# A change to a kernel

A Trainium2 kernel in Tile for eight cores. Each change is traced through the code before it is run; then its result is given, and at the end why.

## The inputs

From the reference program:

~~~python
kernel_name = 'mk_conv_preact_d2_conv_nhwc384_r2_5b3025'
~~~

The reference program's inputs, by name, type and shape, before any split over the cores:

~~~text
x: bfloat16 [16, 56, 56, 192]
L0_conv_A: bfloat16 [192, 192]
L0_conv_Bm: bfloat16 [192, 192]
L0_conv_Cm: bfloat16 [192, 192]
L0_conv_ln1_w: bfloat16 [192]
L0_conv_ln1_b: bfloat16 [192]
L0_conv_ln2_w: bfloat16 [192]
L0_conv_ln2_b: bfloat16 [192]
L0_conv_W1: bfloat16 [192, 768]
L0_conv_b1: bfloat16 [768]
L0_conv_W2: bfloat16 [768, 192]
L0_conv_b2: bfloat16 [192]
L1_conv_qkv_w: bfloat16 [576, 192]
L1_conv_qkv_b: bfloat16 [576]
L1_conv_proj_w: bfloat16 [192, 192]
L1_conv_proj_b: bfloat16 [192]
L1_conv_rpb_table: bfloat16 [169, 12]
~~~

## The kernel

This version passes the check below. Lines that stand in the diff are not repeated here, as marked.

~~~python
import numpy as np
import ml_dtypes
import concourse.bass as bass
import concourse.tile as tile
from concourse import mybir
from concourse.libnrt import PhysicalAddress, get_dma_mask_from_physical, logical_to_physical_core_id
BF = mybir.dt.bfloat16
F32 = mybir.dt.float32
AF = mybir.ActivationFunctionType
OP = mybir.AluOpType
PSUM = bass.MemoryType.PSUM
NT = 49
D = 192
SCALE = 0.25
def input_shard_spec():
    return {"x": (("core_a", "core_b", "hbm"), None, None, None)}
def _np_consts():
    c = {}
    b16 = ml_dtypes.bfloat16
    c["ident"] = np.eye(128, dtype=np.float32).astype(b16)
    perm = np.zeros((128, 4, 128), np.float32)
    for ay in range(2):
        for ax in range(2):
            for img in range(2):
                for wy in range(8):
                    for wx in range(8):
                        k = img * 64 + wy * 8 + wx
                        j = img * 64 + ((wy - ay) % 8) * 8 + ((wx - ax) % 8)
                        perm[k, ay * 2 + ax, j] = 1
    c["perm"] = perm.astype(b16)
    ind = np.zeros((128, 2), np.float32)
    ind[:64, 0] = 1
    ind[64:, 1] = 1
    c["ind"] = ind.astype(b16)
    g = np.zeros((96, 96), np.float32)
    for i in range(96):
        g[i, (i // 6) * 6:(i // 6) * 6 + 6] = 1.0 / (6 * 3136)
    c["g6"] = g
    oh = np.zeros((2, 85, 49, 64), np.float32)
    for n in range(49):
        for m in range(49):
# ... lines 42 to 68 stand in the diff
    cd = {k: nc.inline_tensor(v, name="kc_" + k) for k, v in consts.items()}
    x = ins["x"]
    from contextlib import ExitStack
    with ExitStack() as ctx:
# ... lines 73 to 79 stand in the diff
            t = cp.tile(shape, dt, name=name)
            (eng or nc.scalar).dma_start(t[:], src)
            return t
        ident = cload("ident", [128, 128], BF, cd["ident"][:, :])
        perm = cload("perm", [128, 4, 128], BF, cd["perm"][:, :, :])
        ind = cload("ind", [128, 2], BF, cd["ind"][:, :])
        g6 = cload("g6", [96, 96], F32, cd["g6"][:, :])
        A_s = cload("A_s", [96, 2, D], BF, ins["L0_conv_A"][:, :].rearrange("(h p) m -> p h m", h=2))
        C_s = cload("C_s", [96, 2, D], BF, ins["L0_conv_Cm"][:, :].rearrange("(h p) m -> p h m", h=2))
        W2_s = cload("W2_s", [128, 6, D], BF, ins["L0_conv_W2"][:, :].rearrange("(k p) m -> p k m", p=128))
        B_r = cload("B_r", [96, 2, D], BF, ins["L0_conv_Bm"][:, :].rearrange("(h p) m -> p h m", h=2))
        W1_r = cload("W1_r", [96, 2, 768], BF, ins["L0_conv_W1"][:, :].rearrange("(h p) m -> p h m", h=2))
        lnp = cp.tile([96, 4, 2], BF, name="lnp")
        for i, n in enumerate(("L0_conv_ln1_w", "L0_conv_ln1_b", "L0_conv_ln2_w", "L0_conv_ln2_b")):
            nc.scalar.dma_start(lnp[:, i, :], ins[n][:].rearrange("(h p) -> p h", h=2))
        rows = cp.tile([97, 768 + 576 + D], BF, name="rows")
        nc.scalar.dma_start(rows[96:97, 0:768], ins["L0_conv_b1"][:].rearrange("(o n) -> o n", o=1))
        nc.scalar.dma_start(rows[96:97, 768:768 + 576], ins["L1_conv_qkv_b"][:].rearrange("(o n) -> o n", o=1))
        nc.scalar.dma_start(rows[96:97, 1344:1344 + D], ins["L1_conv_proj_b"][:].rearrange("(o n) -> o n", o=1))
        b2bc = cp.tile([128, D], BF, name="b2bc")
        nc.scalar.dma_start(b2bc[:], ins["L0_conv_b2"][:].rearrange("(o n) -> o n", o=1).broadcast_to([128, D]))
        qkvr = cload("qkvr", [96, 6, D], BF, ins["L1_conv_qkv_w"][:, :].rearrange("(k p) m -> p k m", p=96))
        pwr = cload("pwr", [96, 2, D], BF, ins["L1_conv_proj_w"][:, :].rearrange("(k p) m -> p k m", p=96))
        tab = cp.tile([85, 2, 12], BF, name="tab")
# ... lines 104 to 123 stand in the diff
            gp = pp.tile([96, 2, 2, 2], F32, name="gnp", tag="tr")
            nc.tensor.matmul(gp[:].rearrange("p a b c -> p (a b c)"), g6[:], ss[:].rearrange("p a b c -> p (a b c)"),
                             start=True, stop=True)
            me = sp.tile([96, 2, 2, 2], F32, name="gnm")
            nc.vector.tensor_copy(me[:], gp[:])
            var = sp.tile([96, 2, 2], F32, name="gnv")
            nc.vector.tensor_tensor(var[:], me[:, :, 0, :], me[:, :, 0, :], op=OP.mult)
            nc.vector.tensor_tensor(var[:], me[:, :, 1, :], var[:], op=OP.subtract)
            nc.vector.tensor_scalar(var[:], var[:], 0.0, 1e-5, op0=OP.max, op1=OP.add)
            nc.gpsimd.tensor_tensor(dst[:, :, 0, :], var[:], eps5[:96, 0:4].rearrange("p (a b) -> p a b", a=2), op=OP.pow)
            nc.vector.scalar_tensor_tensor(dst[:, :, 1, :], me[:, :, 0, :], -1.0, dst[:, :, 0, :], op0=OP.mult, op1=OP.mult)
        with ExitStack() as c1:
            big = c1.enter_context(tc.tile_pool(name="big", bufs=1))
            pp = c1.enter_context(tc.tile_pool(name="pp", bufs=1, space=PSUM))
            X = big.tile([128, NT, D], BF, name="X")
            X2 = big.tile([128, NT, D], BF, name="X2")
            G = big.tile([128, NT, D], BF, name="G")
            xv = x[:, :, :, :].rearrange("i (wy ty) (wx tx) c -> (i wy) wx ty (tx c)", ty=7, tx=7)
            for ty in range(7):
                nc.sync.dma_start(X[:, ty * 7:(ty + 1) * 7, :].rearrange("p t c -> p (t c)"), xv[:, :, ty, :])
            with tc.tile_pool(name="prep", bufs=1) as prep:
                lnz = prep.tile([96, 2, 2, 97], BF, name="lnz")
                nc.vector.memset(lnz[:], 0.0)
                for h in range(2):
                    nc.vector.tensor_copy(lnz[:, 0, h, 96:97], lnp[:, 1, h:h + 1])
                    nc.vector.tensor_copy(lnz[:, 1, h, 96:97], lnp[:, 3, h:h + 1])
                lnw = prep.tile([96, 4, 2], F32, name="lnw")
                nc.vector.tensor_copy(lnw[:], lnp[:])
                pb = pp.tile([97, D], F32, name="pb", tag="tr")
                for h in range(2):
                    nc.vector.tensor_scalar(Bs[:96, h, :], B_r[:, h, :], lnw[:, 0, h:h + 1], None, op0=OP.mult)
                    nc.vector.tensor_scalar(W1s[:96, h, :], W1_r[:, h, :], lnw[:, 2, h:h + 1], None, op0=OP.mult)
                    nc.tensor.matmul(pb[:], lnz[:, 0, h, :], B_r[:, h, :], start=h == 0, stop=h == 1)
                nc.vector.tensor_copy(Bs[96:97, 0, :], pb[96:97, :])
                for q in range(2):
                    pb2 = pp.tile([97, 384], F32, name="pb2", tag="f1", bufs=2)
                    for h in range(2):
                        nc.tensor.matmul(pb2[:], lnz[:, 1, h, :], W1_r[:, h, q * 384:(q + 1) * 384], start=h == 0, stop=h == 1)
                    nc.vector.tensor_tensor(W1s[96:97, 0, q * 384:(q + 1) * 384], pb2[96:97, :], rows[96:97, q * 384:(q + 1) * 384], op=OP.add)
                for h in range(2):
                    pt = pp.tile([96, 6, 96], BF, name="pt", tag="tr")
                    for k in range(6):
                        nc.tensor.transpose(pt[:, k, :], qkvr[:, k, h * 96:(h + 1) * 96], ident[:96, :96])
                    nc.vector.tensor_copy(WT[:, h, :], pt[:].rearrange("p a b -> p (a b)"))
                    pt2 = pp.tile([96, 2, 96], BF, name="pt2", tag="tr")
                    for k in range(2):
                        nc.tensor.transpose(pt2[:, k, :], pwr[:, k, h * 96:(h + 1) * 96], ident[:96, :96])
                    nc.vector.tensor_copy(Wp[:96, h, :], pt2[:].rearrange("p a b -> p (a b)"))
# ... lines 172 to 179 stand in the diff
                    for k in range(2):
                        kk = 85 if k == 0 else 84
                        for n in range(nn):
                            nc.tensor.matmul(pbs[0:64, n, :], oh[:kk, k, n0 + n, :], tab[:kk, k, :],
# ... lines 184 to 204 stand in the diff
                    sq = gp1.tile([128, 7, D], BF, name="sq")
                    xs = X[:, ty * 7:(ty + 1) * 7, :]
                    nc.scalar.activation(sq[:, 0:4, :], xs[:, 0:4, :], AF.Square)
                    nc.vector.tensor_tensor(sq[:, 4:7, :], xs[:, 4:7, :], xs[:, 4:7, :], op=OP.mult)
                    for tx in range(7):
                        for h in range(2):
                            first = ty == 0 and tx == 0 and h == 0
                            last = ty == 6 and tx == 6
                            nc.tensor.matmul(st[:, h, 0, :], xs[:, tx, h * 96:(h + 1) * 96], ind[:], start=first, stop=last, skip_group_check=True)
                            nc.tensor.matmul(st[:, h, 1, :], sq[:, tx, h * 96:(h + 1) * 96], ind[:], start=False, stop=last, skip_group_check=True)
                rs = gp1.tile([96, 2, 2, 2], F32, name="rs1")
                gn_finish(pp, gp1, st, rs)
                rb = gp1.tile([96, 2, 2, 2, 64], BF, name="rb")
                for h in range(2):
                    nc.vector.tensor_copy(rb[:, h], rs[:, h].unsqueeze(3).broadcast_to([96, 2, 2, 64]))
                RSp = pp.tile([128, 2, D], F32, name="RSp", tag="tr")
                for k in range(2):
                    for h in range(2):
                        nc.tensor.matmul(RSp[:, k, h * 96:(h + 1) * 96], rb[:, h, k].rearrange("p a b -> p (a b)"), ident[:96, :96],
                                         start=(k == 0 and h == 0), stop=(k == 1 and h == 1), skip_group_check=True)
                RS = big.tile([128, 2, D], BF, name="RS")
                nc.vector.tensor_copy(RS[:], RSp[:])
            groups = [list(range(g, min(g + 4, NT))) for g in range(0, NT, 4)]
            wk = c1.enter_context(tc.tile_pool(name="wk", bufs=2))
            st2 = pp.tile([96, 2, 2, 2], F32, name="st2", tag="st")
            zTs, hTs, xrs, yTs = {}, {}, {}, {}
            hprev = [None]
            def ln_stats(src, ts, n, tag):
                bs = wk.tile([128, 4, 6], F32, name="bs" + tag)
                for i in range(n):
                    nc.vector.bn_stats(bs[:, i, :], src[:, ts + i, :])
                mv = wk.tile([128, 4, 4], F32, name="mv" + tag)
                bsv = bs[:, :n, :]
                d = wk.tile([128, 4, 2], F32, name="dd" + tag)
                nc.vector.tensor_tensor(mv[:, :n, 0:1], bsv[:, :, 1:2], bsv[:, :, 4:5], op=OP.add)
                nc.vector.tensor_tensor(d[:, :n, 0:1], bsv[:, :, 1:2], bsv[:, :, 4:5], op=OP.subtract)
                nc.vector.tensor_tensor(d[:, :n, 0:1], d[:, :n, 0:1], d[:, :n, 0:1], op=OP.mult)
                nc.vector.tensor_tensor(d[:, :n, 1:2], bsv[:, :, 2:3], bsv[:, :, 5:6], op=OP.add)
                nc.vector.scalar_tensor_tensor(d[:, :n, 1:2], d[:, :n, 0:1], 48.0, d[:, :n, 1:2], op0=OP.mult, op1=OP.add)
                nc.vector.tensor_scalar(mv[:, :n, 1:2], mv[:, :n, 0:1], 0.5, None, op0=OP.mult)
                nc.vector.tensor_scalar(d[:, :n, 1:2], d[:, :n, 1:2], 1.0 / 192, 1e-5, op0=OP.mult, op1=OP.add)
                nc.gpsimd.tensor_tensor(mv[:, :n, 2:3], d[:, :n, 1:2], eps5[:, 0:n].unsqueeze(2), op=OP.pow)
                return mv
            def prep_g(g):
                ts = groups[g]
                n, t0 = len(ts), ts[0]
                nc.vector.tensor_tensor(G[:, t0:t0 + n, :], X[:, t0:t0 + n, :], RS[:, 0:1, :].broadcast_to([128, n, D]), op=OP.mult)
                nc.vector.tensor_tensor(G[:, t0:t0 + n, :], G[:, t0:t0 + n, :], RS[:, 1:2, :].broadcast_to([128, n, D]), op=OP.add)
                mv = ln_stats(G, t0, n, "a")
                nc.gpsimd.tensor_tensor(X2[:, t0:t0 + n, :], X[:, t0:t0 + n, :], b2bc[:].unsqueeze(1).broadcast_to([128, n, D]), op=OP.add)
                z = wk.tile([128, 4, D], BF, name="z")
                for i in range(n):
                    nc.vector.tensor_scalar(z[:, i, :], G[:, t0 + i, :], mv[:, i, 1:2], mv[:, i, 2:3], op0=OP.subtract, op1=OP.mult)
                pz = pp.tile([96, 2, 4, 128], BF, name="pz", tag="tr")
                for i in range(n):
                    for h in range(2):
                        nc.tensor.transpose(pz[:, h, i, :], z[:, i, h * 96:(h + 1) * 96], ident[:])
                zT = wk.tile([97, 2, 4, 128], BF, name="zT")
                nc.gpsimd.memset(zT[96:97, 0, :, :], 1.0)
                nc.scalar.copy(zT[:96, :, :n, :], pz[:, :, :n, :])
                zTs[g] = zT
            def scan_g(g):
                ts = groups[g]
                zT = zTs.pop(g)
                hT = wk.tile([96, 2, 4, 128], BF, name="hT", bufs=3)
                for i, t in enumerate(ts):
                    ph = pp.tile([96, 2, 128], F32, name="ph", tag="h", bufs=2)
                    first = True
                    for m in range(2):
                        for h in range(2):
                            kk = 97 if h == 0 else 96
                            nc.tensor.matmul(ph[:, m, :], Bs[:kk, h, m * 96:(m + 1) * 96], zT[:kk, h, i, :],
                                             start=first, stop=False, skip_group_check=True)
                            first = False
                    if hprev[0] is not None:
                        hp, ip = hprev[0]
                        for m in range(2):
                            for h in range(2):
                                nc.tensor.matmul(ph[:, m, :], A_s[:, h, m * 96:(m + 1) * 96], hp[:, h, ip, :],
                                                 start=False, stop=(h == 1), skip_group_check=True)
                    nc.scalar.copy(hT[:, :, i, :], ph[:])
                    hprev[0] = (hT, i)
                hTs[g] = hT
            def post1_g(g):
                ts = groups[g]
                n, t0 = len(ts), ts[0]
                hT = hTs.pop(g)
                xr = wk.tile([128, 4, D], BF, name="xr")
                for i0 in range(0, n, 2):
                    m = min(2, n - i0)
                    pc = pp.tile([128, 2, D], F32, name="pc", tag="acc", bufs=2)
                    for i in range(m):
                        for h in range(2):
                            nc.tensor.matmul(pc[:, i, :], hT[:, h, i0 + i, :], C_s[:, h, :], start=(i == 0 and h == 0), stop=h == 1, skip_group_check=True)
                    nc.scalar.copy(xr[:, i0:i0 + m, :], pc[:, :m, :])
                mv = ln_stats(xr, 0, n, "b")
                y = wk.tile([128, 4, D], BF, name="y")
                for i in range(n):
                    nc.vector.tensor_scalar(y[:, i, :], xr[:, i, :], mv[:, i, 1:2], mv[:, i, 2:3], op0=OP.subtract, op1=OP.mult)
                nc.gpsimd.tensor_tensor(X2[:, t0:t0 + n, :], X2[:, t0:t0 + n, :], xr[:, :n, :], op=OP.add)
                py = pp.tile([96, 2, 4, 128], BF, name="py", tag="tr")
                for i in range(n):
                    for h in range(2):
                        nc.tensor.transpose(py[:, h, i, :], y[:, i, h * 96:(h + 1) * 96], ident[:])
                yT = wk.tile([97, 2, 4, 128], BF, name="yT")
                nc.gpsimd.memset(yT[96:97, 0, :, :], 1.0)
                nc.vector.tensor_copy(yT[:96, :, :n, :], py[:, :, :n, :])
                yTs[g] = yT
            def ffn_g(g):
                ts = groups[g]
                n, t0 = len(ts), ts[0]
                yT = yTs.pop(g)
                hid = wk.tile([128, 6, 512], BF, name="hid")
                for k in range(6):
                    pf = pp.tile([128, 512], F32, name="pf", tag="f1", bufs=2)
                    for h in range(2):
                        kk = 97 if h == 0 else 96
                        nc.tensor.matmul(pf[:, :n * 128], W1s[:kk, h, k * 128:(k + 1) * 128],
                                         yT[:kk, h, :n, :].rearrange("p a b -> p (a b)"), start=h == 0, stop=h == 1)
                    nc.scalar.activation(hid[:, k, :n * 128], pf[:, :n * 128], AF.Gelu)
                for i0 in range(0, n, 2):
                    m = min(2, n - i0)
                    pc = pp.tile([128, 2, D], F32, name="po", tag="acc", bufs=2)
                    for i in range(m):
                        for k in range(6):
                            nc.tensor.matmul(pc[:, i, :], hid[:, k, (i0 + i) * 128:(i0 + i + 1) * 128], W2_s[:, k, :],
                                             start=(i == 0 and k == 0), stop=k == 5, skip_group_check=True)
                    nc.vector.tensor_tensor(x1[:, t0 + i0:t0 + i0 + m, :], pc[:, :m, :], X2[:, t0 + i0:t0 + i0 + m, :], op=OP.add)
                sq = wk.tile([128, 4, D], BF, name="x1sq")
                nc.gpsimd.tensor_tensor(sq[:, :n, :], x1[:, t0:t0 + n, :], x1[:, t0:t0 + n, :], op=OP.mult)
                for i in range(n):
                    t = t0 + i
                    ty, tx = t // 7, t % 7
                    tp = ((tx + 4) % 7) * 7 + (ty + 4) % 7
                    pi = (2 if ty < 3 else 0) + (1 if tx < 3 else 0)
                    px = pp.tile([96, 2, 128], BF, name="px", tag="tr")
                    for h in range(2):
                        nc.tensor.transpose(px[:, h, :], x1[:, t, h * 96:(h + 1) * 96], perm[:, pi, :])
                    nc.vector.tensor_copy(X1T[:96, :, :, tp], px[:])
                    for h in range(2):
                        nc.tensor.matmul(st2[:, h, 0, :], x1[:, t, h * 96:(h + 1) * 96], ind[:], start=(t == 0 and h == 0), stop=t == NT - 1, skip_group_check=True)
                        nc.tensor.matmul(st2[:, h, 1, :], sq[:, i, h * 96:(h + 1) * 96], ind[:], start=False, stop=t == NT - 1, skip_group_check=True)
                ty_done = [ty for ty in range(7) if ty * 7 + 6 in ts]
                for ty in ty_done:
                    dv = x1ras[:, :, :, :].rearrange("i (wy ty) (wx tx) c -> (i wy) wx ty (tx c)", ty=7, tx=7)
                    nc.sync.dma_start(dv[:, :, ty, :], x1[:, ty * 7:(ty + 1) * 7, :].rearrange("p t c -> p (t c)"))
            ng = len(groups)
            for s in range(ng + 3):
                if s < ng:
                    prep_g(s)
                if 0 <= s - 1 < ng:
                    scan_g(s - 1)
                if 0 <= s - 2 < ng:
                    post1_g(s - 2)
                if 0 <= s - 3 < ng:
                    ffn_g(s - 3)
            gn_finish(pp, wk, st2, gn2)
            s97 = wk.tile([96, 2, 2, 97], BF, name="s97")
            nc.vector.memset(s97[:], 0.0)
            for h in range(2):
                nc.vector.tensor_copy(s97[:, h, :, 96:97], gn2[:, h, 1, :].unsqueeze(2))
            for img in range(2):
                for h in range(2):
                    nc.vector.tensor_scalar(Wi[img][:96, h, 0:192], WT[:, h, 0:192], gn2[:, h, 0, img:img + 1], SCALE, op0=OP.mult, op1=OP.mult)
                    nc.vector.tensor_scalar(Wi[img][:96, h, 192:576], WT[:, h, 192:576], gn2[:, h, 0, img:img + 1], None, op0=OP.mult)
                for q in range(2):
                    pw = pp.tile([97, 288], F32, name="pw", tag="f1", bufs=2)
                    for h in range(2):
                        nc.tensor.matmul(pw[:], s97[:, h, img, :], WT[:, h, q * 288:(q + 1) * 288], start=h == 0, stop=h == 1)
                    rt = wk.tile([97, 288], F32, name="rt")
                    nc.vector.tensor_tensor(rt[96:97, :], pw[96:97, :], rows[96:97, 768 + q * 288:768 + (q + 1) * 288], op=OP.add)
                    if q == 0:
                        nc.vector.tensor_scalar(Wi[img][96:97, 0, 0:192], rt[96:97, 0:192], SCALE, None, op0=OP.mult)
# ... lines 378 to 521 stand in the diff
~~~

## The check

Each version is built for the chip and then run in the instruction-level simulator with its race detector on. The run must end, and the outputs must be finite and agree with the reference within bounds. A version can fail by a data race, a semaphore race, a deadlock, NaN or inf, wrong values, a read of memory that it has not written, or a refusal by the build. The simulator fills memory that was never written with NaN and refuses most reads of bytes that still belong to an earlier tile. Tile gives a tile its slot at its first write; tiles of one tag take their slots in the order in which the code first writes them, while other ready work may be reordered; a deadlock over slots is found when the kernel is built. The race detector takes semaphore waits and drains, with what follows from them, as order. Queue order serves between TensorE's matmuls and transposes, except in the row-tile case below; on another engine it does not order a compute instruction's write after an earlier compute instruction's read, whatever the distance. It also counts as data races, when nothing orders them, two engines on one PSUM bank and 32-partition quadrant, reads included; two matmuls from different row tiles of one tiling mode into one bank and quadrant; and two Pool instructions in which different Q7 cores both read or both write the same 16 partitions, the cores being counted from each operand's start partition. A wait on an engine's compute instruction covers its earlier compute instructions. Most reads of SBUF or PSUM bytes last written under another tensor's name are refused, padding included.

## Change 1, to the kernel above

~~~diff
--- before.py
+++ after.py
@@ -42,27 +42,33 @@
             idx = (n % 7 - m % 7 + 6) * 13 + (n // 7 - m // 7 + 6)
             oh[idx // 85, idx % 85, n, m] = 1
     c["oh"] = oh.astype(b16)
-    mask = np.zeros((113, 3, 49), np.float32)
+    mk = np.zeros((4, 49, 49), np.float32)
     for t in range(1, 4):
         for n in range(49):
             for m in range(49):
                 rn = [(n % 7 >= 4) * (t // 2), (n // 7 >= 4) * (t % 2)]
                 rm = [(m % 7 >= 4) * (t // 2), (m // 7 >= 4) * (t % 2)]
                 if rn != rm:
-                    mask[m, t - 1, n] = -100.0
-                    mask[64 + m, t - 1, n] = -100.0
+                    mk[t, m, n] = -100.0
+    mask = np.zeros((113, 3, 49), np.float32)
+    for k, (ta, tb) in enumerate(((0, 1), (2, 2), (2, 3))):
+        mask[:49, k] = mk[ta]
+        mask[64:, k] = mk[tb]
     c["mask"] = mask.astype(b16)
-    ones = np.zeros((113, 32), np.float32)
-    ones[:49, :16] = 1
-    ones[64:113, 16:] = 1
+    ones = np.zeros((113, 2, 32), np.float32)
+    ones[:, 0, :16] = 1
+    ones[:, 1, 16:] = 1
     c["onesblk"] = ones.astype(b16)
     hm = np.zeros((96, 2), np.float32)
     for p in range(96):
         hm[p, (p // 16) % 2] = 1
     c["hmask"] = hm
     return c
-def row_segments(half, n=28):
-    return [(0, 28, 3)] if half == 0 else [(0, 25, 31), (25, 3, 0)]
+CHUNKS = [(0, 0, 4), (0, 4, 4), (1, 0, 4), (1, 4, 2), (1, 6, 2)]
+def row_segments(wy0, nwy):
+    n, y0 = nwy * 7, wy0 * 7 + 3
+    m = min(n, 56 - y0)
+    return [(0, m, y0)] + ([(m, n - m, 0)] if m < n else [])
 def build(tc, ins, outs, comm=True):
     nc = tc.nc
     consts = _np_consts()
@@ -73,7 +79,7 @@
         dram = ctx.enter_context(tc.tile_pool(name="dram", bufs=1, space=bass.MemoryType.DRAM))
         x1ras = dram.tile([2, 56, 56, D], BF, name="x1ras")
         nsend = 8 if comm else 1
-        yall = [dram.tile([nsend, 28, 56, D], BF, name=f"yall{i}") for i in range(4)]
+        yall = [dram.tile([nsend, 7 * c[2], 56, D], BF, name=f"yall{i}") for i, c in enumerate(CHUNKS)]
         out = outs[0]
         cp = ctx.enter_context(tc.tile_pool(name="cp", bufs=1))
         def cload(name, shape, dt, src, eng=None):
@@ -104,20 +110,22 @@
         nc.scalar.dma_start(tab[:, 0, :], ins["L1_conv_rpb_table"][0:85, :])
         nc.scalar.dma_start(tab[0:84, 1, :], ins["L1_conv_rpb_table"][85:169, :])
         maskc = cload("maskc", [113, 3, 49], BF, cd["mask"][:, :, :])
-        onesblk = cload("onesblk", [113, 32], BF, cd["onesblk"][:, :])
+        onesblk = cload("onesblk", [113, 2, 32], BF, cd["onesblk"][:, :, :])
         hmask = cload("hmask", [96, 2], F32, cd["hmask"][:, :])
         Bs = cp.tile([97, 2, D], BF, name="Bs")
         W1s = cp.tile([97, 2, 768], BF, name="W1s")
         WT = cp.tile([96, 2, 576], BF, name="WT")
         Wp = cp.tile([97, 2, D], BF, name="Wp")
-        biasG = cp.tile([113, 2, 2, 3, 2, 4, 49], BF, name="biasG")
+        biasP = cp.tile([113, 3, 3, 2, 2, 49], BF, name="biasP")
+        expB = cp.tile([113, 3, 2, 2, 49], BF, name="expB")
         Wi = [cp.tile([97, 2, 576], BF, name=f"Wi{i}") for i in range(2)]
         gn2 = cp.tile([96, 2, 2, 2], F32, name="gn2")
         eps5 = cp.tile([128, 64], F32, name="eps5")
         nc.vector.memset(eps5[:], -0.5)
         x1 = cp.tile([128, NT, D], BF, name="x1")
-        X1T = cp.tile([97, 2, 128, NT], BF, name="X1T")
-        nc.vector.memset(X1T[96:97, 0, :, :], 1.0)
+        X1T = cp.tile([97, 2, 128, 64], BF, name="X1T")
+        nc.gpsimd.memset(X1T[:, :, :, NT:], 0.0)
+        nc.gpsimd.memset(X1T[96:97, 0, :, :], 1.0)
         def gn_finish(pp, sp, st_ps, dst):
             ss = sp.tile([96, 2, 2, 2], F32, name="gns")
             nc.vector.tensor_copy(ss[:], st_ps[:])
@@ -172,8 +180,7 @@
                 nc.vector.tensor_copy(Wp[96:97, 0, :], rows[96:97, 1344:1344 + D])
                 oh = prep.tile([85, 2, 49, 64], BF, name="oh")
                 nc.scalar.dma_start(oh[:], cd["oh"][:, :, :, :].rearrange("k p n m -> p k n m"))
-                brel = prep.tile([113, 3, 2, 49], BF, name="brel")
-                nc.vector.memset(brel[:], 0.0)
+                brel = prep.tile([113, 3, 2, 2, 49], F32, name="brel")
                 for n0 in range(0, 49, 25):
                     nn = min(25, 49 - n0)
                     pbs = pp.tile([128, 25, 12], F32, name="pbs", tag="f1", bufs=2)
@@ -184,21 +191,13 @@
                                              start=(k == 0 and n == 0), stop=k == 1, skip_group_check=True)
                             nc.tensor.matmul(pbs[64:128, n, :], oh[:kk, k, n0 + n, :], tab[:kk, k, :],
                                              start=(k == 0 and n == 0), stop=k == 1, skip_group_check=True)
-                    v = pbs[:].rearrange("p n (hf j par) -> p par j hf n", hf=2, j=3)
                     for hf in range(2):
-                        nc.vector.tensor_copy(brel[0:49, :, hf, n0:n0 + nn], v[0:49, 0, :, hf, :nn])
-                        nc.vector.tensor_copy(brel[64:113, :, hf, n0:n0 + nn], v[64:113, 1, :, hf, :nn])
-                for wyt in range(2):
-                    for side in range(2):
-                        for w in range(4):
-                            ty = wyt * 2 + (1 if (side == 1 and w == 3) else 0)
-                            for hf in range(2):
-                                dst = biasG[:, wyt, side, :, hf, w, :]
-                                if ty == 0:
-                                    nc.gpsimd.tensor_copy(dst, brel[:, :, hf, :])
-                                else:
-                                    nc.gpsimd.tensor_tensor(dst, brel[:, :, hf, :],
-                                                            maskc[:, ty - 1, :].unsqueeze(1).broadcast_to([113, 3, 49]), op=OP.add)
+                        nc.vector.tensor_copy(brel[:, :, hf, :, n0:n0 + nn],
+                                              pbs[:113, :nn, hf * 6:hf * 6 + 6].rearrange("p n (j par) -> p j par n", j=3))
+                nc.scalar.activation(expB[:].rearrange("p a b c d -> p (a b c d)"), brel[:].rearrange("p a b c d -> p (a b c d)"), AF.Exp)
+                for k in range(3):
+                    nc.vector.tensor_tensor(biasP[:, k].rearrange("p a b c d -> p (a b c) d"), brel[:].rearrange("p a b c d -> p (a b c) d"),
+                                            maskc[:, k, :].unsqueeze(1).broadcast_to([113, 12, 49]), op=OP.add)
             with tc.tile_pool(name="gn1", bufs=2) as gp1:
                 st = pp.tile([96, 2, 2, 2], F32, name="st", tag="st")
                 for ty in range(7):
@@ -378,144 +377,213 @@
                         nc.vector.tensor_copy(Wi[img][96:97, 0, 192:288], rt[96:97, 192:288])
                     else:
                         nc.vector.tensor_copy(Wi[img][96:97, 0, 288:576], rt[96:97, :])
+        NCH = len(CHUNKS)
         def y_slot(ch, r):
             return yall[ch][r].rearrange("r (g i) c -> g r (i c)", g=4)
         def copy_out(ch):
-            img, half = ch // 2, ch % 2
+            img, wy0, nwy = CHUNKS[ch]
             ov = out[:, :, :, :].rearrange("(r i) y x c -> i r y (x c)", i=2)[img]
             yv = yall[ch][:].rearrange("r y x c -> r y (x c)")
-            for r0, n, y0 in row_segments(half):
+            for r0, n, y0 in row_segments(wy0, nwy):
                 nc.sync.dma_start(ov[:, y0:y0 + n, 3 * D:], yv[:, r0:r0 + n, :53 * D])
                 nc.sync.dma_start(ov[:, y0:y0 + n, :3 * D], yv[:, r0:r0 + n, 53 * D:])
         cc = None
         if comm:
-            cc = ctx.enter_context(tc.collective(replica_groups=[list(range(8))], sems=4,
+            cc = ctx.enter_context(tc.collective(replica_groups=[list(range(8))], sems=NCH,
                                                  shared_outs=[y[:] for y in yall]))
-        def deliver(ch, Y):
-            if not comm:
-                if ch < 4:
-                    nc.sync.dma_start(y_slot(ch, 0), Y[:].rearrange("p a b -> p (a b)"))
-                if ch > 0:
-                    copy_out(ch - 1)
-                return
+        def arms():
             for arm in tc.SwitchCoreId([mybir.EngineType.Pool, mybir.EngineType.SP], n=128):
                 rank = arm.logical % 8
-                base = arm.logical - rank
+                yield arm, rank, arm.logical - rank
+        def send(ch, Y):
+            yv = Y.rearrange("p a b -> p (a b)")
+            if not comm:
+                nc.sync.dma_start(y_slot(ch, 0), yv)
+                return
+            for arm, rank, base in arms():
                 if rank == 0:
                     if ch == 0:
                         cc.wait_entry_barrier(synchronizes=[y[:] for y in yall])
-                    if ch < 4:
-                        nc.sync.dma_start(y_slot(ch, 0), Y[:].rearrange("p a b -> p (a b)"))
-                    if ch > 0:
-                        n = 0
-                        for r in range(1, 8):
-                            src = logical_to_physical_core_id(base + r)
-                            n += get_dma_mask_from_physical(src, arm.pa.phys).bit_count()
-                        cc.wait_inc(cc.sems[ch - 1], n, acquire=[yall[ch - 1][:]])
-                        copy_out(ch - 1)
-                elif ch < 4:
+                    nc.sync.dma_start(y_slot(ch, 0), yv)
+                else:
                     dst = logical_to_physical_core_id(base)
                     pa = PhysicalAddress.from_phys(dst)
-                    cc.remote_dma(y_slot(ch, rank), Y[:].rearrange("p a b -> p (a b)"), remote_sem=cc.sems[ch],
-                                  pid=pa.pnc, routing_id=pa.rid, dma_engine_mask=get_dma_mask_from_physical(arm.pa.phys, dst))
+                    cc.remote_dma(y_slot(ch, rank), yv, remote_sem=cc.sems[ch], pid=pa.pnc, routing_id=pa.rid,
+                                  dma_engine_mask=get_dma_mask_from_physical(arm.pa.phys, dst))
+        def receive(ch):
+            if not comm:
+                copy_out(ch)
+                return
+            for arm, rank, base in arms():
+                if rank == 0:
+                    n = 0
+                    for r in range(1, 8):
+                        src = logical_to_physical_core_id(base + r)
+                        n += get_dma_mask_from_physical(src, arm.pa.phys).bit_count()
+                    cc.wait_inc(cc.sems[ch], n, acquire=[yall[ch][:]])
+                    copy_out(ch)
         with ExitStack() as c2:
             kp = c2.enter_context(tc.tile_pool(name="kp", bufs=1))
             wk = c2.enter_context(tc.tile_pool(name="wk2", bufs=2))
             pp = c2.enter_context(tc.tile_pool(name="pp2", bufs=1, space=PSUM))
-            NW = 32
-            CT = NW * 49
-            Kb = [kp.tile([96, 2, NW, 113], BF, name=f"Kb{i}") for i in range(2)]
-            Vb = [kp.tile([113, NW, 6, 32], BF, name=f"Vb{i}") for i in range(2)]
+            NB = 3
+            Kt = [kp.tile([96, 2, 8, 49], BF, name=f"Kt{i}") for i in range(NB)]
+            Qm = [kp.tile([96, 2, 8, 2, 49], BF, name=f"Qm{i}") for i in range(NB)]
+            Vb = [kp.tile([113, 4, 6, 2, 32], BF, name=f"Vb{i}") for i in range(NB)]
             OTt = [kp.tile([97, 2, 14, 112], BF, name=f"OT{i}") for i in range(2)]
+            St = [pp.tile([113, 2, 2, 98], F32, name=f"S{i}") for i in range(4)]
+            for i in range(NB):
+                nc.gpsimd.memset(Vb[i][:], 0.0)
             for i in range(2):
-                nc.gpsimd.memset(Kb[i][:], 0.0)
-                nc.gpsimd.memset(Vb[i][:], 0.0)
                 nc.gpsimd.memset(OTt[i][96:97, 0, :, :], 1.0)
+            for i in range(4):
+                nc.vector.memset(St[i][:], 0.0)
+            acc = kp.tile([96, 392], F32, name="acc")
+            nc.gpsimd.memset(acc[:], 0.0)
             nc.scalar.preload_act_table_set("natural_log_exp_and_others")
-            for ch in range(4):
-                img = ch // 2
-                w0 = ch * NW
-                K, V, OT = Kb[ch % 2], Vb[ch % 2], OTt[ch % 2]
-                W = Wi[img]
-                Q = wk.tile([96, 2, NW, 49], BF, name="Q")
+            blocks = []
+            for ci, (img, wy0, nwy) in enumerate(CHUNKS):
+                blocks += [(ci, img, wy0 + k) for k in range(nwy)]
+            x1rs, Es = {}, {}
+            def load_x1r(ci):
+                img, wy0, nwy = CHUNKS[ci]
+                R = 7 * nwy
                 x1r = wk.tile([112, 14, D], BF, name="x1r")
-                for r0, n, y0 in row_segments(ch % 2):
+                for r0, n, y0 in row_segments(wy0, nwy):
                     for g in range(4):
                         c0 = 3 + g * 14
                         w = 14 if g < 3 else 11
-                        nc.sync.dma_start(x1r[g * 28 + r0:g * 28 + r0 + n, :w, :], x1ras[img, y0:y0 + n, c0:c0 + w, :])
-                    nc.sync.dma_start(x1r[84 + r0:84 + r0 + n, 11:, :], x1ras[img, y0:y0 + n, 0:3, :])
-                for b in range(4):
-                    ws = w0 + b * 8
-                    rh = [X1T[:97, 0, ws:ws + 8, :].rearrange("p a b -> p (a b)"), X1T[:96, 1, ws:ws + 8, :].rearrange("p a b -> p (a b)")]
-                    for qk in range(2):
-                        for m in range(2):
-                            pq = pp.tile([96, 8, 49], F32, name="pq", tag="mm", bufs=2)
-                            c0 = qk * 192 + m * 96
-                            for h in range(2):
-                                kk = 97 if h == 0 else 96
-                                nc.tensor.matmul(pq[:].rearrange("p a b -> p (a b)"), W[:kk, h, c0:c0 + 96], rh[h], start=h == 0, stop=h == 1)
-                            if qk == 0:
-                                nc.vector.tensor_copy(Q[:, m, b * 8:b * 8 + 8, :], pq[:])
-                            else:
-                                nc.vector.tensor_scalar(K[:, m, b * 8:b * 8 + 8, 0:49], pq[:], hmask[:, 0:1], None, op0=OP.mult)
-                                nc.scalar.activation(K[:, m, b * 8:b * 8 + 8, 64:113], pq[:], AF.Copy, scale=hmask[:, 1:2])
-                    wv = [W[:97, 0, 384:576].rearrange("p (s par d) -> p par s d", par=2, d=16), W[:96, 1, 384:576].rearrange("p (s par d) -> p par s d", par=2, d=16)]
-                    for w4 in range(2):
-                        pv = pp.tile([128, 4, 96], F32, name="pv", tag="mm", bufs=2)
-                        for w in range(4):
-                            ww = ws + w4 * 4 + w
-                            for h in range(2):
-                                kk = 97 if h == 0 else 96
-                                for par in range(2):
-                                    nc.tensor.matmul(pv[par * 64:par * 64 + 49, w, :].rearrange("p (s d) -> p s d", d=16),
-                                                     X1T[:kk, h, ww, :], wv[h][:, par], start=(w == 0 and h == 0), stop=h == 1, skip_group_check=True)
-                        wl = b * 8 + w4 * 4
-                        nc.vector.tensor_copy(V[0:49, wl:wl + 4, :, 0:16], pv[0:49].rearrange("p w (s d) -> p w s d", d=16))
-                        nc.scalar.copy(V[64:113, wl:wl + 4, :, 16:32], pv[64:113].rearrange("p w (s d) -> p w s d", d=16))
-                for gw in range(8):
-                    wl = gw * 4
-                    wyt = 1 if (ch % 2 == 1 and gw >= 6) else 0
-                    side = gw % 2
-                    po = pp.tile([96, 2, 4, 49], F32, name="pO", tag="pO")
-                    psm = pp.tile([96, 2 * 4 * 49], F32, name="psm", tag="psm")
-                    Es = []
-                    for j in range(3):
-                        ps = pp.tile([113, 2, 4, 49], F32, name="ps", tag="S", bufs=4)
-                        nc.tensor.matmul(ps[:].rearrange("p a b c -> p (a b c)"), ident[:113, :113],
-                                         biasG[:, wyt, side, j].rearrange("p a b c -> p (a b c)"), start=True, stop=False, skip_group_check=True)
+                        nc.sync.dma_start(x1r[g * R + r0:g * R + r0 + n, :w, :], x1ras[img, y0:y0 + n, c0:c0 + w, :])
+                    nc.sync.dma_start(x1r[3 * R + r0:3 * R + r0 + n, 11:, :], x1ras[img, y0:y0 + n, 0:3, :])
+                x1rs[ci] = x1r
+            def qkv(bi):
+                ci, img, wy = blocks[bi]
+                K, Q, V, W = Kt[bi % NB], Qm[bi % NB], Vb[bi % NB], Wi[img]
+                ws = img * 64 + wy * 8
+                rh = [X1T[:97, 0, ws:ws + 8, 0:49], X1T[:96, 1, ws:ws + 8, 0:49]]
+                for qk in range(2):
+                    for m in range(2):
+                        pq = pp.tile([96, 8, 49], F32, name="pq", tag="mm", bufs=2)
+                        c0 = qk * 192 + m * 96
+                        for h in range(2):
+                            kk = 97 if h == 0 else 96
+                            nc.tensor.matmul(pq[:], W[:kk, h, c0:c0 + 96], rh[h], start=h == 0, stop=h == 1)
+                        if qk == 0:
+                            for par in range(2):
+                                nc.vector.tensor_scalar(Q[:, m, :, par, :], pq[:], hmask[:, par:par + 1], None, op0=OP.mult)
+                        else:
+                            nc.scalar.copy(K[:, m], pq[:])
+                for p2 in range(2):
+                    pv = pp.tile([113, 2, D], F32, name="pv", tag="mm", bufs=2)
+                    for i in range(2):
+                        pr = p2 * 2 + i
+                        for h in range(2):
+                            kk = 97 if h == 0 else 96
+                            xw = X1T[:kk, h, ws + 2 * pr:ws + 2 * pr + 2, :].rearrange("p a b -> p (a b)")[:, 0:113]
+                            nc.tensor.matmul(pv[:, i, :], xw, W[:kk, h, 384:576], start=(i == 0 and h == 0), stop=h == 1, skip_group_check=True)
+                    for par in range(2):
+                        dst = V[:, p2 * 2:p2 * 2 + 2, :, par, par * 16:par * 16 + 16]
+                        src = pv[:].rearrange("p w (s par d) -> p w s par d", s=6, par=2)[:, :, :, par, :]
+                        (nc.vector.tensor_copy if par else nc.scalar.copy)(dst, src)
+            def scores(g):
+                bi, side = g // 2, g % 2
+                ci, img, wy = blocks[bi]
+                K, Q = Kt[bi % NB], Qm[bi % NB]
+                kinds = [(None, 0)[side * i] if wy < 7 else (2 if side * i else 1) for i in range(2)]
+                es = []
+                for j in range(3):
+                    S = St[(g * 3 + j) % 4]
+                    sv = S[:].rearrange("p a b c -> p a (b c)")
+                    first = True
+                    for i in range(2):
+                        if kinds[i] is not None:
+                            nc.tensor.matmul(sv[:, i, :], ident[:113, :113], biasP[:, kinds[i], j].rearrange("p a b c -> p (a b c)"),
+                                             start=first, stop=False, skip_group_check=True)
+                            first = False
+                    for i in range(2):
                         for hf in range(2):
-                            for w in range(4):
-                                nc.tensor.matmul(ps[:, hf, w, :], K[32 * j:32 * j + 32, hf, wl + w, :], Q[32 * j:32 * j + 32, hf, wl + w, :],
-                                                 start=False, stop=True, skip_group_check=True)
-                        E = wk.tile([113, 2, 4, 49], BF, name="E", bufs=6)
-                        nc.scalar.activation(E[:], ps[:], AF.Exp)
-                        Es.append(E)
-                    for j in range(3):
-                        E = Es[j]
-                        nc.tensor.matmul(psm[32 * j:32 * j + 32, :], onesblk[:], E[:].rearrange("p a b c -> p (a b c)"), start=True, stop=True, skip_group_check=True)
+                            for c in range(2):
+                                w = side * 4 + i * 2 + c
+                                nc.tensor.matmul(S[64 * c:64 * c + 49, i, hf, :], K[32 * j:32 * j + 32, hf, w, :],
+                                                 Q[32 * j:32 * j + 32, hf, w].rearrange("p a b -> p (a b)"),
+                                                 start=kinds[0] is None and kinds[1] is None, stop=True, skip_group_check=True)
+                    E = wk.tile([113, 2, 2, 2, 49], BF, name="E", bufs=9)
+                    nc.scalar.activation(E[:].rearrange("p a b c d -> p (a b c d)"), S[:].rearrange("p a b c -> p (a b c)"), AF.Exp)
+                    nf = sum(k is None for k in kinds)
+                    if nf:
+                        eng = nc.gpsimd if j == 2 else nc.vector
+                        ev = E[:].rearrange("p a b c d -> p a (b c d)")[:, :nf, :]
+                        eng.tensor_tensor(ev, ev, expB[:, j].rearrange("p b c d -> p (b c d)").unsqueeze(1).broadcast_to([113, nf, 196]), op=OP.mult)
+                    es.append(E)
+                Es[g] = es
+            def attend(g):
+                bi, side = g // 2, g % 2
+                ci, img, wy = blocks[bi]
+                V, OT = Vb[bi % NB], OTt[ci % 2]
+                es = Es.pop(g)
+                R = 7 * CHUNKS[ci][2]
+                po = pp.tile([96, 2, 2, 2, 49], F32, name="pO", tag="pO")
+                psm = pp.tile([96, 2, 2, 2, 49], F32, name="psm", tag="psm")
+                for j in range(3):
+                    E = es[j]
+                    for c in range(2):
+                        for par in range(2):
+                            nc.tensor.matmul(psm[32 * j:32 * j + 32, :, :, c, :], onesblk[64 * c:64 * c + 49, par, :],
+                                             E[64 * c:64 * c + 49, :, :, par, :].rearrange("p a b n -> p b a n"),
+                                             start=c == 0 and par == 0, stop=par == 1, skip_group_check=True)
+                    for i in range(2):
                         for hf in range(2):
-                            for w in range(4):
-                                nc.tensor.matmul(po[32 * j:32 * j + 32, hf, w, :], V[:, wl + w, hf * 3 + j, :], E[:, hf, w, :],
-                                                 start=(hf == 0 and w == 0), stop=True, skip_group_check=True)
-                    lns = wk.tile([96, 392], F32, name="lns")
-                    nc.scalar.activation(lns[:], psm[:], AF.Ln)
-                    rec = wk.tile([96, 2, 4 * 49], F32, name="rec")
-                    nc.scalar.activation(rec[:].rearrange("p a b -> p (a b)"), lns[:], AF.Exp, scale=-1.0)
-                    for hf in range(2):
-                        sd, wy = gw % 2, gw // 2
-                        dst = OT[:96, hf].rearrange("p i (g r) -> p g i r", g=4)[:, sd * 2:sd * 2 + 2, :, wy * 7:wy * 7 + 7]
-                        nc.vector.tensor_tensor(dst, po[:, hf].rearrange("p (g v) (t y) -> p g (v t) y", g=2, t=7),
-                                                rec[:, hf, :].rearrange("p (g i y) -> p g i y", g=2, i=14), op=OP.mult)
+                            for par in range(2):
+                                for c in range(2):
+                                    nc.tensor.matmul(po[32 * j:32 * j + 32, hf, i, c, :], V[64 * c:64 * c + 49, side * 2 + i, hf * 3 + j, par, :],
+                                                     E[64 * c:64 * c + 49, i, hf, par, :],
+                                                     start=i == 0 and hf == 0 and par == 0 and c == 0, stop=par == 1, skip_group_check=True)
+                lns = wk.tile([96, 392], F32, name="lns")
+                nc.scalar.activation(lns[:], psm[:].rearrange("p a b c d -> p (a b c d)"), AF.Ln)
+                rec = wk.tile([96, 2, 196], F32, name="rec")
+                nc.scalar.activation(rec[:].rearrange("p a b -> p (a b)"), lns[:], AF.Exp, scale=-1.0)
+                lsq = wk.tile([96, 392], F32, name="lsq")
+                nc.gpsimd.tensor_tensor(lsq[:], lns[:], lns[:], op=OP.mult)
+                nc.gpsimd.tensor_tensor(acc[:], acc[:], lsq[:], op=OP.add)
+                y = wy - CHUNKS[ci][1]
+                for hf in range(2):
+                    dst = OT[:96, hf, :, :4 * R].rearrange("p i (g r) -> p g i r", g=4)[:, side * 2:side * 2 + 2, :, y * 7:y * 7 + 7]
+                    nc.vector.tensor_tensor(dst, po[:, hf].rearrange("p g v (t y) -> p g (v t) y", t=7),
+                                            rec[:, hf, :].rearrange("p (g i y) -> p g i y", g=2, i=14), op=OP.mult)
+            def project(ci):
+                OT, x1r = OTt[ci % 2], x1rs.pop(ci)
+                M = 28 * CHUNKS[ci][2]
                 Y = wk.tile([112, 14, D], BF, name="Y")
                 for i0 in range(0, 14, 2):
                     pr = pp.tile([112, 2, D], F32, name="pr", tag="mm", bufs=2)
                     for i in range(2):
                         for h in range(2):
                             kk = 97 if h == 0 else 96
-                            nc.tensor.matmul(pr[:, i, :], OT[:kk, h, i0 + i, :], Wp[:kk, h, :], start=(i == 0 and h == 0), stop=h == 1, skip_group_check=True)
-                    nc.vector.tensor_tensor(Y[:, i0:i0 + 2, :], pr[:], x1r[:, i0:i0 + 2, :], op=OP.add)
-                deliver(ch, Y)
-            deliver(4, None)
+                            nc.tensor.matmul(pr[:M, i, :], OT[:kk, h, i0 + i, :M], Wp[:kk, h, :], start=(i == 0 and h == 0), stop=h == 1, skip_group_check=True)
+                    nc.vector.tensor_tensor(Y[:M, i0:i0 + 2, :], pr[:M], x1r[:M, i0:i0 + 2, :], op=OP.add)
+                send(ci, Y[:M])
+            last_of = {}
+            for bi, b in enumerate(blocks):
+                last_of[b[0]] = bi
+            ng = 2 * len(blocks)
+            load_x1r(0)
+            qkv(0)
+            received = 0
+            for g in range(ng + 1):
+                if g < ng:
+                    scores(g)
+                if g % 2 == 0 and g // 2 + 1 < len(blocks):
+                    qkv(g // 2 + 1)
+                if g >= 1:
+                    attend(g - 1)
+                    bi = (g - 1) // 2
+                    ci = blocks[bi][0]
+                    if (g - 1) % 2 == 1 and bi == last_of[ci]:
+                        if ci + 1 < NCH:
+                            load_x1r(ci + 1)
+                        project(ci)
+                    elif (g - 1) % 2 == 0 and bi == last_of[ci] and ci > 0:
+                        receive(ci - 1)
+            receive(NCH - 1)
 def kernel(tc, ins, outs):
     build(tc, ins, outs, comm=True)
~~~

### Trace

1. Hunks in order.
- Constants: `mask` gets a new layout by `(ta, tb)`; `onesblk` becomes [113, 2, 32]; `CHUNKS` has five entries; `row_segments` takes `wy0, nwy`.
- `yall`: five DRAM tiles of `7 * c[2]` rows.
- Constant pool: `biasG` becomes `biasP` and `expB`. `X1T` widens from 49 to 64 columns, with two Pool memsets in place of one Vector memset.
- Prep: `brel` is F32 over 113 partitions; `expB` and `biasP` are made from it.
- Delivery: `deliver` splits into `send` and `receive`, with `sems=NCH`.
- Main phase: per-block `Kt`, `Qm`, `Vb`; four persistent PSUM tiles `St`; tags mm, pO, psm; `scores`, `attend`, `project`; Pool work on `acc`.

2. Masks and bias. `mask[64:, k] = mk[tb]` covers 49 rows, 64 to 112, and `mask[:49, k]` the first 49. Rows 49 to 63 stay zero. `pbs[:113, ...]` is fully written, because `oh` has 64 columns per half and so both matmuls write 64 partitions. `brel` columns 0 to 24 and 25 to 48 come from the two `n0` trips. `biasP` and `expB` are therefore written and finite in all rows before use.

3. Segments and chunks. `(0,0,4)` gives (0,28,3). `(1,6,2)` gives n=14, y0=45, m=11: segments (0,11,45) and (11,3,0). `(0,4,4)` gives (0,25,31) and (25,3,0), as in the old constant. Output rows are covered once. `x1r` uses 4·R partitions: 112 for R=28 and 56 for R=14, and `project` cuts at M=28·nwy to match.

4. PSUM space. `St` takes four banks (392 fp32 is 1568 bytes each), `mm` two, `pO` one and `psm` one: eight of eight. The sum fits.

5. `St` contents. Can the 113-row `AF.Exp` read something unwritten in rows 49 to 63? `nc.vector.memset(St[i][:], 0.0)` wrote them, and a bias matmul rewrites rows 0 to 112 where it runs. First trip, g=0: kinds (None, None), every score matmul has `start` true. A later `start` clears bits only, not data, and each column is written once per half. For g=1: kinds (None, 0); the identity matmul for i=1 has `start` true and clears all four quadrants; i=0 then overwrites and i=1 adds. For wy=7 both kinds exist; the second identity matmul meets clear bits and overwrites. The arithmetic closes.

6. Row tiles in `scores`. For one j all score matmuls come from `K[32 * j:32 * j + 32, ...]`, one row tile, into `St[(g * 3 + j) % 4]`. c selects column tile 0 or 64, hence different quadrants. The next user of the same bank has another j, for example g=0 j=0 and g=1 j=1. Between them stands the `AF.Exp` read, which must wait on the first and be waited for by the second. That ordering closes this place.

7. Row tiles in `attend`. The old sums used `onesblk[:]` with 113 rows. The new line is `nc.tensor.matmul(psm[32 * j:32 * j + 32, :, :, c, :], onesblk[64 * c:64 * c + 49, par, :], ...`. With c=0 the operands start at partition 0 with 49 rows; with c=1 they start at partition 64 with 49 rows. The Trainium skill, on TensorE, takes a tile's row position from where the operands start in SBUF. 49 rows need more than one 32-row strip, so a 64-row tile holds each: row tiles 0 and 64 of one mode, both with a 32-wide column tile at 32j.

8. Do those two meet in one bank and quadrant? For j=0 the order is (c=0, par=0), (c=0, par=1), (c=1, par=0), (c=1, par=1). All four write `psm[0:32, ...]`, bank psm, quadrant 0; the columns differ, but they are the same RAM. Does anything stand between (c=0, par=1) and (c=1, par=0)? They are consecutive on TensorE, with no other engine's instruction between. The Trainium skill's PSUM page says different row tiles cannot access the same bank at the same time, and that software must synchronise them. Tile gives two TensorE instructions queue order only, which does not suffice across row tiles. The suspicion holds.

9. The `po` loop repeats it more tightly: c is innermost, so `V[64 * c:64 * c + 49, ...]` alternates row tiles 0 and 64 on every instruction into `po[32 * j:32 * j + 32, hf, i, c, :]`, one bank and one quadrant. This occurs for every group g and every j.

10. One doubt: could c=0 be built as a full 128-row tile, a different mode from c=1? The printed lines set no tile position, so the size rests on the builder. 49 rows at partition 0 fit a 64-row tile, as at partition 64, so equal modes are the natural reading; the forecast carries this small uncertainty.

11. Pool memsets of `X1T`. `nc.gpsimd.memset(X1T[:, :, :, NT:], 0.0)` starts at partition 0 over 97 partitions, so core 6 writes partition 96. The next line `nc.gpsimd.memset(X1T[96:97, 0, :, :], 1.0)` starts at partition 96, so core 0 writes it. The bytes of h=0, columns 49 to 63 are written by both. The Trainium skill on GPSIMD says consecutive Pool instructions are not a barrier between the cores. Whether Tile puts a wait on this same-engine write after write is not shown; if not, this is a second race of the same kind, met earlier.

12. Other Pool work. `lsq` and `acc` start at partition 0 in each operand, so each core stays on its own partitions. The in-place `eng.tensor_tensor(ev, ev, ...)` on E also starts at 0. `Vb` memset precedes the `V` writes from ACT and Vector, tracked by Tile. As to the partition rule these close; the same-engine order of `lsq` and `acc` rests on Tile's waits, the question of step 11.

13. V and X1T reads. `xw` takes 113 of 128 elements: 49 real, 15 pad, 49 real. The pad is written by the Pool memset. `pv` is written on all 113 partitions. The V copies fill columns 0 to 15 for par 0 and 16 to 31 for par 1, and the rest is memset zero. No unwritten read.

14. Slots and semaphores. `E` has nine buffers against at most six live. `x1r` has two and `load_x1r(ci + 1)` precedes `project(ci)`: two live. Five semaphores serve five chunks, one wait each. `receive(ci - 1)` comes after the previous `send`, so no cycle appears.

15. Weighing: values, space and waits close. The row-tile writes of `psm` and `po` lie on every schedule, with nothing between them; the `X1T` memsets are a possible earlier race of the same class. The expected failure is a data race reported by the detector, most likely on PSUM in `attend`.

Verdict before the run: it fails with a data race (chance of passing: 10 in 100).

### Result

The version failed with a data race.

~~~text
concourse.bass_interp.WorkerRaceCondition: Worker process crashed during simulation: 1 (exit code 1), 2 (exit code 1), 3 (exit code 1), 4 (exit code 1), 5 (exit code 1), 6 (exit code 1), 7 (exit code 1), 8 (exit code 1)
Worker 1 raised bass_rust.PsumBankConflict: PSUM bank conflict (core 0): PE WRITE(psm_3535) and the earlier PE WRITE(psm_3535) both use PSUM bank 7, partitions 0-31, and nothing orders them: the earlier instruction is PE instruction #3856 and engine PE is only synchronized with PE instructions through #3792. PSUM collision: two Tensor Engine matmuls from different row tiles (stationary operands at SBUF partitions 0 and 64, tiling mode 64x32) write the same PSUM bank quadrant (partitions 0-31 and 0-31) without ordering. The PE array runs different row tiles of one tiling mode concurrently; on t [cut]
Prior Instruction I-3537 :  PE Matmult out=[dt.float32@psm_3535_set:[[392, 32], [98, 4], [1, 49]]] in=[dt.bfloat16@E_3441_set+49:[[392, 49], [98, 2], [196, 2], [1, 49]], dt.bfloat16@onesblk_143_set+32:[[64, 49], [1, 32]]] start_tensor_calc=False stop_tensor_calc=True tile_size=(64, 32) tile_position=(0, 0) ldweights=False  layer=timed_kernel
Current Instruction I-3538 :  PE Matmult out=[dt.float32@psm_3535_set+49:[[392, 32], [98, 4], [1, 49]]] in=[dt.bfloat16@E_3441_set+25088:[[392, 49], [98, 2], [196, 2], [1, 49]], dt.bfloat16@onesblk_143_set+4096:[[64, 49], [1, 32]]] start_tensor_calc=False stop_tensor_calc=False tile_size=(64, 32) tile_position=(64, 0) ldweights=False  layer=timed_kernel
Prior Instruction Traceback:
File "kernel.py", line 589, in kernel
build(tc, ins, outs, comm=True)
File "kernel.py", line 578, in build
attend(g - 1)
File "kernel.py", line 531, in attend
nc.tensor.matmul(psm[32 * j:32 * j + 32, :, :, c, :], onesblk[6
~~~

## Trying a fix

Steps 7 to 9 found it: PE instructions I-3537 and I-3538 write `psm`, bank 7, partitions 0-31, from row tiles 0 and 64 in mode 64x32. The repair gives each `c` its own bank, holding both its sums and its products, so `po` is mended too.

~~~diff
--- before.py
+++ after.py
@@ -523,22 +523,23 @@
                 es = Es.pop(g)
                 R = 7 * CHUNKS[ci][2]
-                po = pp.tile([96, 2, 2, 2, 49], F32, name="pO", tag="pO")
-                psm = pp.tile([96, 2, 2, 2, 49], F32, name="psm", tag="psm")
+                at = [pp.tile([96, 2, 2, 2, 49], F32, name=f"at{c}", tag=f"at{c}") for c in range(2)]
                 for j in range(3):
                     E = es[j]
                     for c in range(2):
                         for par in range(2):
-                            nc.tensor.matmul(psm[32 * j:32 * j + 32, :, :, c, :], onesblk[64 * c:64 * c + 49, par, :],
+                            nc.tensor.matmul(at[c][32 * j:32 * j + 32, 0, :, :, :], onesblk[64 * c:64 * c + 49, par, :],
                                              E[64 * c:64 * c + 49, :, :, par, :].rearrange("p a b n -> p b a n"),
-                                             start=c == 0 and par == 0, stop=par == 1, skip_group_check=True)
+                                             start=par == 0, stop=par == 1, skip_group_check=True)
                     for i in range(2):
                         for hf in range(2):
                             for par in range(2):
                                 for c in range(2):
-                                    nc.tensor.matmul(po[32 * j:32 * j + 32, hf, i, c, :], V[64 * c:64 * c + 49, side * 2 + i, hf * 3 + j, par, :],
+                                    nc.tensor.matmul(at[c][32 * j:32 * j + 32, 1, hf, i, :], V[64 * c:64 * c + 49, side * 2 + i, hf * 3 + j, par, :],
                                                      E[64 * c:64 * c + 49, i, hf, par, :],
-                                                     start=i == 0 and hf == 0 and par == 0 and c == 0, stop=par == 1, skip_group_check=True)
+                                                     start=False, stop=par == 1, skip_group_check=True)
                 lns = wk.tile([96, 392], F32, name="lns")
-                nc.scalar.activation(lns[:], psm[:].rearrange("p a b c d -> p (a b c d)"), AF.Ln)
+                lv = lns[:].rearrange("p (a b c d) -> p a b c d", a=2, b=2, c=2)
+                for c in range(2):
+                    nc.scalar.activation(lv[:, :, :, c, :], at[c][:, 0, :, :, :], AF.Ln)
                 rec = wk.tile([96, 2, 196], F32, name="rec")
                 nc.scalar.activation(rec[:].rearrange("p a b -> p (a b)"), lns[:], AF.Exp, scale=-1.0)
@@ -549,6 +550,8 @@
                 for hf in range(2):
                     dst = OT[:96, hf, :, :4 * R].rearrange("p i (g r) -> p g i r", g=4)[:, side * 2:side * 2 + 2, :, y * 7:y * 7 + 7]
-                    nc.vector.tensor_tensor(dst, po[:, hf].rearrange("p g v (t y) -> p g (v t) y", t=7),
-                                            rec[:, hf, :].rearrange("p (g i y) -> p g i y", g=2, i=14), op=OP.mult)
+                    rv = rec[:, hf, :].rearrange("p (g i y) -> p g i y", g=2, i=14)
+                    for c in range(2):
+                        nc.vector.tensor_tensor(dst[:, :, c * 7:c * 7 + 7, :], at[c][:, 1, hf, :, :].rearrange("p g (t y) -> p g t y", t=7),
+                                                rv[:, :, c * 7:c * 7 + 7, :], op=OP.mult)
             def project(ci):
                 OT, x1r = OTt[ci % 2], x1rs.pop(ci)
~~~

Each bank of `at` now meets one row tile, 64 * c. PSUM stays at 4 + 2 + 2 = 8 banks, each `at` tile 1568 bytes. The first sum matmul per bank and quadrant clears the bits; products use other columns and overwrite, then add. The `lns` layout is unchanged. Scores keep one row tile per bank between reads. What remains is risk from later, unreached parts: the remote sends, Pool work and values. Chance of passing: 77 in 100.

The patched version passed the check.

The run confirms that the version with one bank for each `c` passes the check; it was not run on a chip. The patch cures the fault, since row tiles 0 and 64 no longer meet in a bank. The `po` lines had no failing run of their own, so their part is not proven alone. Given up: the sums now share banks with the products, so the `AF.Ln` reads must also wait for the product matmuls; one Ln becomes two and two Vector multiplies become four.

## Why change 1 failed

Different row tiles of one tiling mode may not write one PSUM bank and quadrant at once, disjoint columns included, and software must order them. The rule is on the Trainium skill's PSUM page. Before the change, `onesblk[:]` and `V[:, wl + w, hf * 3 + j, :]` contracted all 113 rows from partition 0, so there was one row tile and queue order served.

The conflict is a real one on trn2: that page reports such writes measured as error 1004 from four fp32 columns per matmul; each sum matmul here writes 196.

The trace in hindsight. The trace's forecast was right. Steps 7 and 8 decided it, and step 10's doubt is settled by the message, whose two tile sizes are equal.

Step 14's "at most six live" holds on a recount: the program calls `scores(g)` before `attend(g - 1)`, with three E tiles each.

Step 11 left the `X1T` memsets open, because it did not know whether Tile puts a wait between them. The patched version keeps both lines and passes, so the checker finds no race there; the chip is not settled by that. Step 9's `po` conflict is real by the same rule, though the run stopped at `psm`.

To carry over. When a matmul's contraction is cut into row strips, here 49 rows at SBUF partitions 0 and 64, check that matmuls from different row tiles of one tiling mode write different PSUM banks or quadrants, or that software orders them, since queue order on TensorE does not separate them.
